# A change to a kernel

A Trainium2 kernel in raw Bass. Each change is traced through the code before it is run; then its result is given, and at the end why.

## The inputs

The reference program's inputs, by name, type and shape:

~~~text
x: float32 [1, 2048, 256]
ctx_1024: float32 [1, 1601, 256]
L0_attn_w_qkv: float32 [768, 256]
L0_attn_w_out: float32 [256, 256]
L0_attn_b_out: float32 [256]
L0_xattn_w_cq: float32 [256]
L0_xattn_b_cq: float32 []
L0_xattn_w_c: float32 [256]
L0_xattn_b_c: float32 []
L0_xattn_w_q: float32 [256]
L0_xattn_b_q: float32 []
L0_xattn_W_l: float32 [256, 1024]
L0_xattn_b_l: float32 [256]
L0_ffn_Wm: float32 [256, 256]
L0_ffn_bm: float32 [256]
L0_ffn_expert_emb: float32 [32, 16]
L0_ffn_W1: float32 [16, 32, 128]
L0_ffn_b1: float32 [16, 128]
L0_ffn_W2: float32 [16, 128, 32]
L0_ffn_b2: float32 [16, 32]
L0_ffn_Wo: float32 [256, 256]
L0_ffn_bo: float32 [256]
~~~

## The kernel

This version passes the check below. Parts that the changes do not touch are left out, as marked.

~~~python
from contextlib import ExitStack
import concourse.bass as bass
from concourse import mybir
F32 = mybir.dt.float32
F32R = mybir.dt.float32r
BF16 = mybir.dt.bfloat16
ALU = mybir.AluOpType
ACT = mybir.ActivationFunctionType
AX = mybir.AxisListType
P = 128
T = 2048
D = 256
KD = D // P
NB = T // P
CH = 512
NC = T // CH
BPC = CH // P
LN_EPS = 1e-5
NH, HD = 16, 16
HG = 4
# ... lines 21 to 27 left out
L = 1601
LB = (L + P - 1) // P
LLAST = L - (LB - 1) * P
LPAD = L + L % 2
FH, FD = 8, 32
NE, EI = 16, 128
EG = 4
NEG = NE // EG
NEGBIG = -1e30
# ... lines 37 to 39 left out
def at(i, n=1):
    return bass.ds(i, n)
def fresh(eng, i, top, least=0):
# ... lines 43 to 47 left out
class Chain:
    def __init__(self, eng, sem, base=0):
        self.eng, self.sem, self.base, self.n = eng, sem, base, 0
    def then(self, instruction):
        instruction.then_inc(self.sem, 1)
        self.n += 1
    def wait(self):
        self.eng.wait_ge(self.sem, self.base + self.n)
    def link(self, instruction):
        self.then(instruction)
        self.wait()
class Phase:
# ... lines 60 to 66 left out
    def sb(self, name, shape, dt=F32):
        return self.stack.enter_context(self.nc.sbuf_tensor(f"{self.name}_{name}", shape, dt))
    def ps(self, name, shape, dt=F32):
        return self.stack.enter_context(self.nc.psum_tensor(f"{self.name}_{name}", shape, dt))
    def sem(self, name):
        return self.stack.enter_context(self.nc.semaphore(f"{self.name}_{name}"))
# ... lines 73 to 100 left out
class Turn:
    def __init__(self, ph, name, banks, ident):
        self.banks, self.ident = banks, ident
        self.turned, self.high_done, self.low_done = (
            ph.sem(f"{name}_{n}") for n in ("turned", "high_done", "low_done"))
# ... lines 106 to 115 left out
    def high(self, act, hi, c, k, plain=None):
        n = c * KD + k
        act.wait_ge(self.turned, n + 1)
        if plain is not None:
            act.activation(plain, self.banks[n % 2], ACT.Copy)
        act.activation(hi, self.banks[n % 2], ACT.Copy).then_inc(self.high_done, 1)
# ... lines 122 to 125 left out
def phase_qkv(nc, io, keep):
    with Phase(nc, "qkv") as ph:
        x = ph.sb("x", [P, NB, D])
        w = ph.sb("w", [P, KD, 3 * D])
        wh, wl = ph.sb("wh", [P, KD, 3 * D], F32R), ph.sb("wl", [P, KD, 3 * D], F32R)
        ident = ph.sb("ident", [P, P])
        xh, xl = ph.sb("xh", [P, KD, T], F32R), ph.sb("xl", [P, KD, T], F32R)
        parts = ph.sb("parts", [P, 3, 3, CH], BF16)
        rem = ph.sb("rem", [P, 3, CH])
        banks = ph.ps("banks", [P, 8, CH])
        ln = LayerNorm(ph, "ln")
        turn = Turn(ph, "turn", (banks[:, 0, :], banks[:, 1, :]), ident)
        ident_in, w_in, wh_done, w_split, qk_ready, p1_ready, r1_ready, p2_ready, p3_ready, v_ready, v_out, v_out_act = map(ph.sem, (
            "ident_in", "w_in", "wh_done", "w_split", "qk_ready", "p1_ready", "r1_ready", "p2_ready", "p3_ready", "v_ready", "v_out", "v_out_act"))
        x_in = [ph.sem(f"x_in{c}") for c in range(NC)]
        stored = [ph.sem(f"stored{n}") for n in range(3)]
# ... lines 142 to 197 left out
        def _(act):
            def first(n):
# ... lines 200 to 203 left out
            def second(n):
                act.wait_ge(r1_ready, n + 1)
                act.activation(parts[:, n % 3, 1, :], rem[:, n % 3, :], ACT.Copy).then_inc(p2_ready, 1)
            def high(c):
                for k in range(KD):
                    turn.high(act, xh[:, k, tokens(c)], c, k)
# ... lines 210 to 259 left out
def ring_items(steps, tiles, ahead, lag):
    ns, wait = len(steps), 6
# ... lines 262 to 272 left out
    before = with_rows([(0, u) for u in range(ahead)])
# ... lines 274 to 286 left out
def phase_attention(nc, io, keep):
    with Phase(nc, "att") as ph:
        qst, kst = ph.sb("qst", [P, NH * T], BF16), ph.sb("kst", [P, NH * T], BF16)
        vg = ph.sb("vg", [P, NB, HG, 32])
        prob = ph.sb("prob", [P, 3, HG, CH])
# ... lines 292 to 302 left out
        banks = ph.ps("banks", [P, 8, CH])
        S, O, RING = 0, 4, (5, 6, 7)
# ... lines 305 to 316 left out
        before, plan = ring_items(steps, tiles, AHEAD, LAG)
        last_plan = [[[item for item in slot if not item[1]] for slot in step] for step in plan]
        flat = lambda p: [item for step in p for slot in step for item in slot]
# ... lines 320 to 328 left out
        CHAIN = 4
# ... lines 330 to 468 left out
        def _(dve):
# ... lines 470 to 475 left out
            def split_maxima(r, qc, reduced):
                chain = Chain(dve, chain_s, (r * NC + qc) * CHAIN)
# ... lines 478 to 494 left out
            def scale_output(g, qc, bank, n):
                dve.wait_ge(ring_read, FIRST + g * ITEMS + n)
                turned = banks[:, bank, :].rearrange("p (b h d) -> p b h d", b=BPC, h=HG)
                dve.reciprocal(rden[:, :, :], turned[:, :, :, HD]).then_inc(rden_ready, 1)
                dve.wait_ge(rden_ready, g * NC + qc + 1)
                return dve.tensor_tensor(keep["attn"][:, qc * BPC:(qc + 1) * BPC, at(g * (HG * HD), HG * HD)]
                                         .rearrange("p b (h d) -> p b h d", h=HG), turned[:, :, :, 0:HD],
                                         rden[:, :, :].unsqueeze(3).broadcast_to([P, BPC, HG, HD]), ALU.mult)
# ... lines 503 to 537 left out
def phase_projection(nc, io, keep):
    x1, cn, cT, ch, cl = (keep[n] for n in ("x1", "cn", "cT", "ch", "cl"))
    with Phase(nc, "proj") as ph:
        w, bias, ident = ph.sb("w", [P, KD, D]), ph.sb("bias", [P, D]), ph.sb("ident", [P, P])
        wh, wl = ph.sb("wh", [P, KD, D], F32R), ph.sb("wl", [P, KD, D], F32R)
        ah, al = ph.sb("ah", [P, KD, T], F32R), ph.sb("al", [P, KD, T], F32R)
        banks = ph.ps("banks", [P, 8, CH])
# ... lines 545 to 547 left out
        w_in, x_in, wh_done, w_split, xb_done, o_ready, o_added = map(ph.sem, (
# ... lines 549 to 557 left out
        def _(pool):
            pool.wait_ge(x_in, 32)
            for b in range(NB):
                pool.tensor_tensor(x1[:, b, :], x1[:, b, :], bias[:, :], ALU.add).then_inc(xb_done, 1)
        @block.vector
        def _(dve):
            dve.wait_ge(w_in, 32)
            dve.tensor_copy(wh[:, :, :], w[:, :, :]).then_inc(wh_done, 1)
            dve.wait_ge(wh_done, 1)
            dve.tensor_tensor(wl[:, :, :], w[:, :, :], wh[:, :, :], ALU.subtract).then_inc(w_split, 1)
# ... lines 568 to 575 left out
            for c in range(NC):
                for b in range(c * BPC, (c + 1) * BPC):
                    dve.wait_ge(o_ready, b + 1)
                    dve.wait_ge(xb_done, b + 1)
                    dve.tensor_tensor(x1[:, b, :], banks[:, 4 + b % 2, 0:D], x1[:, b, :], ALU.add).then_inc(o_added, 1)
# ... lines 581 to 606 left out
        def _(pe):
# ... lines 608 to 624 left out
            pe.wait_ge(w_split, 1)
# ... lines 626 to 632 left out
def phase_cross(nc, io, keep):
    cT = keep["cT"]
    with Phase(nc, "cross") as ph:
# ... lines 636 to 640 left out
        prob, total, rtotal = ph.sb("prob", [P, L]), ph.sb("total", [P, NB]), ph.sb("rtotal", [P, NB])
        pTh, pTl = ph.sb("pTh", [P, LB, P], F32R), ph.sb("pTl", [P, LB, P], F32R)
        banks = ph.ps("banks", [P, 8, CH])
        S, R, O = 0, 4, 6
        GROUPS = [list(range(t, min(t + 4, LB))) for t in range(0, LB, 4)]
        NGR = len(GROUPS)
        rows = lambda t: P if t < LB - 1 else LLAST
        in_, q_in, split_s, split_done, cw_s, cw_ready, s_ready, nm_ready, exp_done, turned, high_done, low_done, \
            o_ready, r_ready, o_done, qT_split = map(ph.sem, (
# ... lines 650 to 661 left out
        def _(pool):
# ... lines 663 to 666 left out
            pool.tensor_tensor(ql[:, 0:LB - 1, :], q[:, 0:LB - 1, :], qh[:, 0:LB - 1, :], ALU.subtract).then_inc(split_done, 1)
            pool.tensor_tensor(ql[0:LLAST, LB - 1, :], q[0:LLAST, LB - 1, :], qh[0:LLAST, LB - 1, :],
                               ALU.subtract).then_inc(split_done, 1)
        @block.vector
        def _(dve):
            def weigh(i, first=False):
                for k in range(KD):
                    dve.tensor_scalar(cw[:, k, :], cT[:, k, at(i * P, P)], wcol[:, 0, k:k + 1], wcol[:, 1, k:k + 1],
                                      ALU.mult, ALU.add).then_inc(cw_s, 1)
# ... lines 676 to 678 left out
                dve.tensor_tensor(cwl[:, :, :], cw[:, :, :], cwh[:, :, :], ALU.subtract).then_inc(cw_ready, 1)
            def maximum(i):
                dve.wait_ge(s_ready, i + 1)
                dve.tensor_reduce(keep["nmax"][:, at(i)], banks[:, S:S + 4, :].rearrange("p b c -> p (b c)")[:, 0:L],
                                  AX.X, ALU.max, negate=True).then_inc(nm_ready, 1)
            def low(i):
                for g, ts in enumerate(GROUPS):
                    dve.wait_ge(high_done, i * NGR + g + 1)
                    r = rows(ts[-1])
                    dve.tensor_tensor(pTl[0:r, ts[0]:ts[-1] + 1, :], banks[0:r, R + g % 2, 0:len(ts) * P]
                                      .rearrange("p (t c) -> p t c", c=P), pTh[0:r, ts[0]:ts[-1] + 1, :],
                                      ALU.subtract).then_inc(low_done, 1)
            def normalise(i):
                dve.reciprocal(rtotal[:, at(i)], total[:, at(i)]).then_inc(r_ready, 1)
                dve.wait_ge(r_ready, i + 1)
                dve.wait_ge(o_ready, i + 1)
                dve.tensor_scalar(keep["c2q"][:, at(i), :].rearrange("p a d -> p (a d)"), banks[:, O, 0:D],
                                  rtotal[:, at(i)], None, ALU.mult).then_inc(o_done, 1)
# ... lines 697 to 701 left out
            dve.tensor_tensor(qTl[:, :, :], qT[:, :, :], qTh[:, :, :], ALU.subtract).then_inc(qT_split, 1)
# ... lines 703 to 715 left out
        def _(act):
            def exponent(i):
                act.wait_ge(nm_ready, i + 1)
                act.activation(prob[:, :], banks[:, S:S + 4, :].rearrange("p b c -> p (b c)")[:, 0:L], ACT.Exp,
                               bias=keep["nmax"][:, at(i)], accum_out=total[:, at(i)]).then_inc(exp_done, 1)
            def high(i):
                for g, ts in enumerate(GROUPS):
                    act.wait_ge(turned, i * NGR + g + 1)
                    r = rows(ts[-1])
                    act.activation(pTh[0:r, ts[0]:ts[-1] + 1, :], banks[0:r, R + g % 2, 0:len(ts) * P]
                                   .rearrange("p (t c) -> p t c", c=P), ACT.Copy).then_inc(high_done, 1)
# ... lines 727 to 732 left out
        def _(pe):
# ... lines 734 to 744 left out
            def turn(i, g, first=False):
# ... lines 746 to 752 left out
                last.then_inc(turned, 1)
            def attend(i):
                pe.wait_ge(low_done, (i + 1) * NGR)
                pe.wait_ge(o_done, FREE + i)
                split_product(pe, banks[:, O, 0:D], [(pTh[0:rows(t), t, :], pTl[0:rows(t), t, :], qh[0:rows(t), t, :],
                                                      ql[0:rows(t), t, :]) for t in range(LB)]).then_inc(o_ready, 1)
# ... lines 759 to 776 left out
def phase_fuse(nc, io, keep):
    x1, cn, cT, ch, cl, c2q = (keep[n] for n in ("x1", "cn", "cT", "ch", "cl", "c2q"))
    with Phase(nc, "fuse") as ph:
        ident, ones = ph.sb("ident", [P, P]), ph.sb("ones", [P, P])
        w = ph.sb("w", [P, 4 * KD, D])
        wh, wl = ph.sb("wh", [P, 3 * KD, D], F32R), ph.sb("wl", [P, 3 * KD, D], F32R)
        bias, wc, bs = ph.sb("bias", [P, D]), ph.sb("wc", [P, D]), ph.sb("bs", [P, 3])
        junk, rowc = ph.sb("junk", [P, D]), ph.sb("rowc", [P, NB])
        smax, e = ph.sb("smax", [P, NB]), ph.sb("e", [P, NB])
        one = ph.sb("one", [P, 8])
# ... lines 787 to 790 left out
        banks = ph.ps("banks", [P, 8, CH])
# ... lines 792 to 794 left out
        in_, chain_s, w_split, xb_done, mul_done, mh_done, ml_done, z_ready, z_added, sm, sm_e, sm_pe, w_fused = map(ph.sem, (
# ... lines 796 to 800 left out
        def _(sp):
            sp.dma_start(wc[:, :], io["w_c"].partition_broadcast(P)).then_inc(in_, 16)
            for n, name in enumerate(("b_c", "b_q", "b_cq")):
                sp.dma_start(bs[:, n:n + 1], io[name].partition_broadcast(P)).then_inc(in_, 16)
# ... lines 805 to 807 left out
            sp.dma_start(bias[:, :], io["b_l"].partition_broadcast(P)).then_inc(in_, 16)
        @block.gpsimd
        def _(pool):
            pool.wait_ge(in_, 128)
            for b in range(NB):
                pool.tensor_tensor(x1[:, b, :], x1[:, b, :], bias[:, :], ALU.add).then_inc(xb_done, 1)
        @block.vector
        def _(dve):
            chain = Chain(dve, chain_s)
            dve.wait_ge(in_, 128)
            for b in range(NB):
                if b:
                    chain.wait()
                chain.then(dve.tensor_tensor_reduce(junk[:, :], cn[:, b, :], wc[:, :], 1.0, 0.0, ALU.mult, ALU.add,
                                                    rowc[:, b:b + 1]))
            chain.wait()
# ... lines 824 to 826 left out
            dve.tensor_reduce(one[:, 0:1], smax[:, :], AX.X, ALU.max).then_inc(sm, 1)
            low_parts = slice(KD, 3 * KD)
            chain.link(dve.tensor_copy(wh[:, low_parts, :], w[:, low_parts, :]))
            dve.tensor_tensor(wl[:, low_parts, :], w[:, low_parts, :], wh[:, low_parts, :], ALU.subtract).then_inc(w_split, 1)
            dve.wait_ge(sm_pe, 1)
            dve.tensor_reduce(one[0:1, 1:2], banks[0:1, SM, 0:P], AX.X, ALU.max, negate=True).then_inc(sm, 1)
# ... lines 833 to 837 left out
            dve.tensor_scalar(q2c[0:1, :], banks[0:1, SM + 1, 0:D], one[0:1, 4:5], None, ALU.mult).then_inc(sm, 1)
# ... lines 839 to 843 left out
            chain.wait()
            chain.link(dve.tensor_copy(wh[:, 0:KD, :], w[:, 0:KD, :]))
            dve.tensor_tensor(wl[:, 0:KD, :], w[:, 0:KD, :], wh[:, 0:KD, :], ALU.subtract).then_inc(w_fused, 1)
            def low_q(c):
                for k in range(KD):
# ... lines 849 to 852 left out
                    dve.tensor_tensor(mul[:, k, :], turn_q.banks[n % 2], cT[:, k, tokens(c)], ALU.mult).then_inc(mul_done, 1)
                    turn_q.low(dve, qTh[:, c % 2, k, :], qTl[:, c % 2, k, :], c, k)
                for k in range(KD):
                    dve.wait_ge(mh_done, c * KD + k + 1)
                    dve.tensor_tensor(ml[:, c % 2, k, :], mul[:, k, :], mh[:, c % 2, k, :], ALU.subtract).then_inc(ml_done, 1)
            def low_n(c):
                for k in range(KD):
                    turn_n.low(dve, keep["nh"][:, k, tokens(c)], keep["nl"][:, k, tokens(c)], c, k)
            low_q(0)
            for c in range(NC):
                if c + 1 < NC:
                    low_q(c + 1)
                for b in range(c * BPC, (c + 1) * BPC):
                    dve.wait_ge(z_ready, b + 1)
                    dve.wait_ge(xb_done, b + 1)
                    dve.tensor_tensor(x1[:, b, :], banks[:, 4 + b % 2, 0:D], x1[:, b, :], ALU.add).then_inc(z_added, 1)
# ... lines 869 to 875 left out
        def _(act):
            act.wait_ge(sm, 3)
            act.activation(e[:, :], smax[:, :], ACT.Exp, bias=one[:, 2:3], accum_out=one[:, 3:4]).then_inc(sm_e, 1)
            def high_q(c):
                for k in range(KD):
                    if c >= 2:
                        act.wait_ge(z_ready, (c - 1) * BPC)
                    turn_q.high(act, qTh[:, c % 2, k, :], c, k)
                for k in range(KD):
                    act.wait_ge(mul_done, c * KD + k + 1)
                    act.activation(mh[:, c % 2, k, :], mul[:, k, :], ACT.Copy).then_inc(mh_done, 1)
            def high_n(c):
                for k in range(KD):
                    turn_n.high(act, keep["nh"][:, k, tokens(c)], c, k)
# ... lines 890 to 898 left out
        def _(pe):
# ... lines 900 to 906 left out
            for b in range(NB):
                last = pe.matmul(banks[0:1, SM + 1, 0:D], e[:, b:b + 1], cn[:, b, :], start=b == 0, stop=b == NB - 1)
# ... lines 909 to 920 left out
            def fuse(c):
                pe.wait_ge(ml_done, (c + 1) * KD)
                pe.wait_ge(turn_q.low_done, (c + 1) * KD)
                if c == 0:
                    pe.wait_ge(w_split, 1)
                    pe.wait_ge(w_fused, 1)
                for b in range(c * BPC, (c + 1) * BPC):
# ... lines 928 to 930 left out
                    terms = [(ch[:, k, tok], cl[:, k, tok], wh[:, k, :], wl[:, k, :]) for k in range(KD)]
                    terms += [(qTh[:, c % 2, k, own], qTl[:, c % 2, k, own], wh[:, KD + k, :], wl[:, KD + k, :])
                              for k in range(KD)]
                    terms += [(mh[:, c % 2, k, own], ml[:, c % 2, k, own], wh[:, 2 * KD + k, :], wl[:, 2 * KD + k, :])
                              for k in range(KD)]
                    split_product(pe, banks[:, 4 + b % 2, 0:D], terms).then_inc(z_ready, 1)
# ... lines 937 to 942 left out
                    turn_norm(c - 1)
            turn_norm(NC - 1)
def phase_route(nc, io, keep):
    nh, nl, stack, wT = (keep[n] for n in ("nh", "nl", "stack", "wT"))
    with Phase(nc, "route") as ph:
        ident, identb = ph.sb("ident", [P, P]), ph.sb("identb", [P, P], BF16)
        w, wh, wl = ph.sb("w", [P, KD, D]), ph.sb("wh", [P, KD, D], F32R), ph.sb("wl", [P, KD, D], F32R)
        HE = FH * NE
        gw, gh, gl = ph.sb("gw", [P, HE // 2]), ph.sb("gh", [P, HE // 2], F32R), ph.sb("gl", [P, HE // 2], F32R)
# ... lines 952 to 975 stand in the diff
                    for h in range(4):
                        sp.dma_start(stack[rows * FD:(rows + 1) * FD, n, h, :].bitcast(F32),
                                     src[h * FD:(h + 1) * FD, n % 2, :].bitcast(F32))\
# ... lines 979 to 1052 stand in the diff
                    act.activation(wT[:, c * 2 + q // 2, q % 2, :], src, ACT.Copy).then_inc(copied, 1)
# ... lines 1054 to 1060 stand in the diff
                    n = c * KD + k
                    if n >= 2:
                        pe.wait_ge(tl_done, n - 1)
                    feat = slice(k * P, (k + 1) * P)
                    split_product(pe, banks[:, X + n % 2, :], [(wh[:, j, feat], wl[:, j, feat], nh[:, j, tokens(c)],
                                                                nl[:, j, tokens(c)]) for j in range(KD)]).then_inc(h_ready, 1)
            def gate(c):
                pe.wait_ge(tl_done, (c + 1) * KD)
                for b in range(BPC):
                    for k in range(KD):
                        tok, at_ = slice(b * P, (b + 1) * P), b * P + k * (HE // 2)
                        last = split_product(pe, banks[:, GB + c % 2, at_:at_ + HE // 2],
# ... lines 1073 to 1079 stand in the diff
                    dst = banks[0:96, TB + q // 2, :].bitcast(BF16)
                    for b in range(BPC):
                        last = pe.transpose(dst[:, (q % 2) * CH + b * P:(q % 2) * CH + (b + 1) * P],
# ... lines 1083 to 1092 stand in the diff
    acc = keep["v"][:, 0:8, :].rearrange("p (q h c) d -> p q h (c d)", q=2, h=2)
    prod = keep["v"][:, 8:16, :].rearrange("p (q h c) d -> p q h (c d)", q=2, h=2)
    hid0 = keep["attn"][:, :, :].rearrange("p (e h c) d -> p e h (c d)", e=EG, h=2)
    high, low = (a[:, :, :].rearrange("p k t -> p (k t)") for a in (nh, nl))
    R = KD * NC
# ... lines 1098 to 1122 stand in the diff
        def back(r, j, by):
            return (r, j - by) if j >= by else (r - 1, j - by + NHALF)
        def pair_of(x):
            return x % 3
        def earlier_tiles(x):
            last = x - 3 if x >= 3 else max(y for y in range(NX) if pair_of(y) == x) - NX
            return last + 1
        def wait_from(eng, sem, value, r):
            if not isinstance(r, int) or value > 0:
# ... lines 1132 to 1142 stand in the diff
                             x2[:, c * BPC:(c + 1) * BPC, :]).then_inc(stored, 16)
# ... lines 1144 to 1151 stand in the diff
                q = n // NEG
                pool.wait_ge(prod_ready, r * NHALF + 2 * n + 2)
                if n % NEG >= 2:
                    pool.wait_ge(added, r * 6 + 3 * q + n % NEG - 1)
                pool.tensor_tensor(acc[:, q, :, :], acc[:, q, :, :], prod[:, n % 2, :, :], ALU.add).then_inc(added, 1)
            with pool.Fori(0, R) as r:
                for n in range(NST):
                    if n % NEG:
                        add(r, n)
        @block.tensor
        def _(pe):
            def first(r, n, e):
                x = n * EG + e
                wait_from(pe, gelu_done, r * NX + earlier_tiles(x), r)
                g = n % NEG
                for h in range(2):
                    last = pe.matmul(banks[:, A + 2 * pair_of(x) + h, :], w1[:, g * EG + e, :],
                                     stack[0:96, at(r), 2 * (n // NEG) + h, :].rearrange("p a t -> p (a t)"), start=True, stop=True)
                last.then_inc(a_ready, 1)
            def widen(r, i, combined_before=None):
                n, h = i // 2, i % 2
                wait_from(pe, wide_copied, r * NHALF + i, r)
                if combined_before is not None:
                    pe.wait_ge(comb_out, combined_before)
                pe.matmul(banks[:, W, :], spread_w[:, h * NEG + n % NEG, :],
                          wT[:, at(r), n // NEG, :].rearrange("p a t -> p (a t)"), start=True, stop=True).then_inc(wide_ready, 1)
            def second(r, i):
                n, h = i // 2, i % 2
                if h == 0:
                    pe.wait_ge(gelu_done, r * NX + (n + 1) * EG)
                wait_from(pe, prod_ready, r * NHALF + i, r)
                for e in range(EG):
                    last = pe.matmul(banks[32 * e:32 * e + 32, B, :], w2[:, (n % NEG) * EG + e, :],
                                     hid[n % 2][:, e, h, :], start=True, stop=True)
                last.then_inc(b_ready, 1)
            def combine(r, q, copied):
                pe.wait_ge(added, r * 6 + 3 * q + 3)
                pe.wait_ge(wide_copied, copied)
                for h in range(2):
                    hh = 2 * q + h
                    last = pe.matmul(banks[32 * hh:32 * hh + 32, W, :], sum_w[:, :], acc[:, q, h, :], start=True, stop=True)
                last.then_inc(sum_ready, 1)
            def round_(loop, lone=False):
                for j in range(NHALF):
                    r = fresh(pe, loop, R - 1, 1)
                    for e in range(2):
                        first(r, j // 2, 2 * (j % 2) + e)
                    combined_before = None
                    if j == COMBINE[0]:
                        combine(r, 0, r * NHALF + j - 1)
                        combined_before = 2 * r + 1
                    if j == COMBINE[1] and not lone:
                        combine(r - 1, 1, r * NHALF + j - 1)
                        combined_before = 2 * r
                    if j >= 2 or not lone:
# ... lines 1207 to 1215 stand in the diff
            second(R - 1, NHALF - 2)
            widen(R - 1, NHALF - 1)
# ... lines 1218 to 1224 stand in the diff
                terms = []
                for k in range(KD):
                    own = at(((b // BPC) * KD + k) * CH + (b % BPC) * P, P)
                    terms.append((high[:, own], low[:, own], woh[:, k, :], wol[:, k, :]))
                split_product(pe, banks[:, A + b % 2, 0:D], terms).then_inc(out_ready, 1)
        @block.scalar
        def _(act):
            def gelu(r, n, e):
                x = n * EG + e
                act.wait_ge(a_ready, r * NX + x + 1)
                if e == 0:
                    wait_from(act, b_ready, r * NHALF + 2 * n - 2, r)
                pair = A + 2 * pair_of(x)
# ... lines 1238 to 1244 stand in the diff
            with act.Fori(1, R) as r:
                for n in range(NST):
                    for e in range(EG):
                        gelu(r, n, e)
        @block.vector
        def _(dve):
            def copy_wide(r, i):
                dve.wait_ge(wide_ready, r * NHALF + i + 1)
                wait_from(dve, prod_ready, r * NHALF + i - 3, r)
                dve.tensor_copy(wide[:, (i // 2) % 2, i % 2, :], banks[:, W, :]).then_inc(wide_copied, 1)
            def weigh(r, i):
                n, h = i // 2, i % 2
                q, g = n // NEG, n % NEG
                dve.wait_ge(wide_copied, r * NHALF + i + 1)
                if h == 0:
                    if g == 0:
                        wait_from(dve, sum_ready, 2 * r + q - 1, r)
                    elif g < 3:
                        wait_from(dve, added, r * 6 + 3 * q, r)
                    else:
                        dve.wait_ge(added, r * 6 + 3 * q + 1)
                dst = acc[:, q] if g == 0 else prod[:, n % 2]
                dve.wait_ge(b_ready, r * NHALF + i + 1)
                dve.scalar_tensor_tensor(out=dst[:, h, :], in0=banks[:, B, :], scalar=b2[:, g:g + 1],
                                         in1=wide[:, n % 2, h, :], op0=ALU.add, op1=ALU.mult).then_inc(prod_ready, 1)
            def copy_combined(r, q):
                dve.wait_ge(sum_ready, 2 * r + q + 1)
                wait_from(dve, comb_low, 2 * r + q, r)
                rows = slice(64 * q, 64 * q + 64)
                dve.tensor_copy(combined[rows, :], banks[rows, W, :]).then_inc(comb_out, 1)
            def split_combined(r, q):
                rows, own = slice(64 * q, 64 * q + 64), at(r * CH, CH)
                dve.wait_ge(comb_out, 2 * r + q + 1)
                dve.tensor_copy(high[rows, own], combined[rows, :]).then_inc(comb_high, 1)
                dve.wait_ge(comb_high, 2 * r + q + 1)
                dve.tensor_tensor(low[rows, own], combined[rows, :], high[rows, own], ALU.subtract).then_inc(comb_low, 1)
            def round_(loop, lone=False):
                for j in range(NHALF):
                    r = fresh(dve, loop, R - 1, 1)
                    now = None
                    if j == COMBINE[0]:
                        now = (r, 0)
                    if j == COMBINE[1] and not lone:
                        now = (r - 1, 1)
                    if now:
                        copy_combined(*now)
                    if j >= 2 or not lone:
                        weigh(*back(r, j, 2))
                    if j >= 1 or not lone:
# ... lines 1294 to 1309 stand in the diff
            weigh(R - 1, NHALF - 2)
            copy_wide(R - 1, NHALF - 1)
            weigh(R - 1, NHALF - 1)
            copy_combined(R - 1, 1)
            split_combined(R - 1, 1)
            for b in range(NB):
                dve.wait_ge(out_ready, b + 1)
                dve.wait_ge(x_ready, b + 1)
                dve.tensor_tensor(x2[:, b, :], banks[:, A + b % 2, 0:D], x2[:, b, :], ALU.add).then_inc(out_added, 1)
# ... lines 1319 to 1325 left out
def program(nc, io, stop_after=99):
    keep = {}
    with ExitStack() as stack:
        def sb(name, shape, dt=F32):
            keep[name] = stack.enter_context(nc.sbuf_tensor("keep_" + name, shape, dt))
        for name in ("v", "attn"):
            sb(name, [P, NB, D])
        phase_qkv(nc, io, keep)
        phase_attention(nc, io, keep)
        keep["cn"], keep["c2q"] = keep["v"], keep["attn"]
        sb("x1", [P, NB, D])
        sb("ch", [P, KD, T], F32R)
        sb("cl", [P, KD, T], F32R)
        keep["nh"], keep["nl"] = keep["ch"], keep["cl"]
        with ExitStack() as inner:
            keep["cT"] = inner.enter_context(nc.sbuf_tensor("keep_cT", [P, KD, T], F32))
            keep["nmax"] = inner.enter_context(nc.sbuf_tensor("keep_nmax", [P, NB], F32))
            phase_projection(nc, io, keep)
            phase_cross(nc, io, keep)
# ... lines 1345 to 1350 stand in the diff
    import numpy as np
    g = {k: np.asarray(v) for k, v in inputs.items()}
    c = np.ascontiguousarray
    a = {"x": g["x"][0], "ctx": g["ctx_1024"][0], "ctxT": g["ctx_1024"][0].T,
         "wqkvT": g["L0_attn_w_qkv"].T, "ident": np.eye(P, dtype=np.float32)}
    a["ones"] = np.ones((P, P), np.float32)
    a["ctxT"] = np.pad(a["ctxT"], ((0, 0), (0, LPAD - L)))
    a["woutT"], a["b_out"] = g["L0_attn_w_out"].T, g["L0_attn_b_out"]
    a["wlT"], a["b_l"] = g["L0_xattn_W_l"].T, g["L0_xattn_b_l"]
# ... lines 1360 to 1366 left out
    a["wm"], a["bm"], a["wo"], a["bo"] = f("Wm"), f("bm").reshape(KD, P).T, f("Wo"), f("bo")
    gate = np.zeros((4, FD, 4, NE), np.float32)
    for h in range(4):
        gate[h, :, h, :] = f("expert_emb")
    a["gate"] = gate.reshape(P, 4 * NE)
    a["iota"] = np.tile(np.arange(NE, 0, -1, dtype=np.float32), (P, 1))
    a["w1"] = np.tile(f("W1").transpose(1, 0, 2).reshape(FD, NE * EI), (3, 1))
    a["b1"], a["w2"] = f("b1").T, f("W2").transpose(1, 0, 2)
    a["b2"] = f("b2").reshape(NEG, EG * FD).T
    a["sum_w"] = np.tile(np.eye(FD, dtype=np.float32), (EG, 1))
    spread = np.zeros((3, 2, NE, 2, NEG, EG, FD), np.float32)
    for h in range(2):
        for e in range(NE):
            spread[:, h, e, h, e // EG, e % EG, :] = 1.0
    a["spread_w"] = spread.reshape(96, 2 * NEG, P)
    future = np.triu(np.full((P, P), NEGBIG, np.float32), 1)
    a["mask_qk"], a["mask_kq"] = future, future.T
    return {k: c(v) for k, v in a.items()}
SCRATCH = {"qk_parts": ((2, 3, D, T), BF16)}
def declare(nc, arrays):
    from concourse import mybir as _mybir
    io = {}
    for name, a in arrays.items():
        io[name] = nc.dram_tensor(f"in_{name}", a.shape, _mybir.dt.from_np(a.dtype), kind="ExternalInput").ap()
    for name, (shape, dt) in SCRATCH.items():
        io[name] = nc.dram_tensor(f"scratch_{name}", shape, dt, kind="Internal").ap()
    io["out"] = nc.dram_tensor("out", (T, D), F32, kind="ExternalOutput").ap()
    return io
def kernel(**inputs):
# ... lines 1396 to 1399 left out
    io = declare(nc, arrays)
    program(nc, io)
    r = _run(nc, [{f"in_{k}": v for k, v in arrays.items()}], core_ids=[0])
    return r.results[0]["out"].reshape(1, T, D)
~~~

## The check

Each version is built for the chip and then run in the instruction-level simulator with its race detector on. The run must end, and the outputs must be finite and agree with the reference within bounds. A version can fail by a data race, a semaphore race, a deadlock, NaN or inf, wrong values, a read of memory that it has not written, or a refusal by the build. The simulator fills memory that was never written with NaN and refuses most reads of bytes that still belong to an earlier tile.

## Change 1, to the kernel above

~~~diff
--- before.py
+++ after.py
@@ -952,24 +952,41 @@
         bcol, iota = ph.sb("bcol", [P, KD]), ph.sb("iota", [P, NE])
         th, tl = ph.sb("th", [P, 2, CH], F32R), ph.sb("tl", [P, 2, CH], F32R)
         G = BPC * FH
-        row = {n: ph.sb(n, [P, G, NE]) for n in ("shifted", "expd", "prob", "eq", "cand", "first", "rest", "second", "wgt", "rem")}
+        row = {n: ph.sb(n, [P, G, NE]) for n in ("wgt", "rem")}
+        rows = keep["attn"][:, :, :].rearrange("p b d -> p (b d)").rearrange("p (n g e) -> p n g e", g=G, e=NE)
+        row.update((n, rows[:, i, :, :]) for i, n in enumerate(("shifted", "expd", "eq", "cand", "first", "rest", "second", "chosen")))
         col = {n: ph.sb(n, [P, G]) for n in ("max", "sum", "rsum", "top", "pick")}
+        free = keep["v"][:, :, :].rearrange("p b d -> p (b d)")
+        w1f = free[0:96, 0:NE * EI]
+        wof = free[:, NE * EI:NE * EI + KD * D].rearrange("p (k d) -> p k d", k=KD)
         parts = ph.sb("parts", [P, BPC, FH // 2, 3, 2 * NE], BF16)
         banks = ph.ps("banks", [P, 8, CH])
         X, GB, TB = 0, 2, 4
-        in_, chain_s, w_split, h_ready, th_done, tl_done, stacked0, stacked1, g_ready, shifted, expd, w1_done, rem_done, \
-            w2_done, w3_done, turned, copied, identb_in = map(ph.sem, (
-                "in", "dve_chain", "w_split", "h_ready", "th_done", "tl_done", "stacked0", "stacked1", "g_ready", "shifted",
-                "expd", "w1_done", "rem_done", "w2_done", "w3_done", "turned", "copied", "identb_in"))
+        in_, chain0, chain1, w_high, w_split, h_ready, th_done, tl_done, stacked0, stacked1, g_ready, shifted, expd, weighed, \
+            rem_done, p1_done, p2_done, p3_done, turned, copied, identb_in, ffn_in, ffn_split = map(ph.sem, (
+                "in", "chain0", "chain1", "w_high", "w_split", "h_ready", "th_done", "tl_done", "stacked0", "stacked1",
+                "g_ready", "shifted", "expd", "weighed", "rem_done", "p1_done", "p2_done", "p3_done", "turned", "copied",
+                "identb_in", "ffn_in", "ffn_split"))
         stacked = (stacked0, stacked1)
+        HB = BPC // 2
+        def half(a, x):
+            return a[:, x * (G // 2):(x + 1) * (G // 2)]
+        def wide(name, x):
+            return half(row[name], x).rearrange("p (b q h) e -> p b q (h e)", b=HB, q=FH // 2)
+        def part(x, n):
+            return parts[:, x * HB:(x + 1) * HB, :, n, :]
         block = ph.stack.enter_context(nc.Block())
         @block.sync
         def _(sp):
             for dst, name in ((ident, "ident"), (gw, "gate"), (bcol, "bm"), (iota, "iota")):
                 sp.dma_start(dst[:, :], io[name]).then_inc(in_, 16)
             sp.dma_start(w[:, :, :], io["wm"].rearrange("(k p) f -> p k f", p=P)).then_inc(in_, 16)
+            for dst, name in ((w1f, "w1"), (keep["b1"][:, :], "b1"), (keep["b2"][:, :], "b2"), (keep["sum_w"][:, :], "sum_w"),
+                              (keep["w2"][:, :, :], "w2")):
+                sp.dma_start(dst, io[name]).then_inc(ffn_in, 16)
+            sp.dma_start(keep["bias"][:, :], io["bo"].partition_broadcast(P)).then_inc(ffn_in, 16)
+            sp.dma_start(wof, io["wo"].rearrange("(k p) f -> p k f", p=P)).then_inc(ffn_in, 16)
             for n in range(KD * NC):
-                c, k = n // KD, n % KD
                 sp.wait_ge(th_done, n + 1)
                 sp.wait_ge(tl_done, n + 1)
                 for rows, src in enumerate((th, tl, th)):
@@ -979,74 +996,118 @@
                             .then_inc(stacked[n % 2], 16)
             for s in stacked:
                 sp.wait_ge(s, 12 * 16 * KD * NC // 2)
+            sp.wait_ge(ffn_in, 112)
         @block.gpsimd
         def _(pool):
             pool.dma_start(identb[:, :], io["ident"]).then_inc(identb_in, 16)
+            pool.dma_start(keep["spread_w"][:, :, :], io["spread_w"]).then_inc(identb_in, 16)
+            def remainders(c):
+                for x in range(2):
+                    pool.wait_ge(p1_done, 2 * c + x + 1)
+                    if c >= 1:
+                        pool.wait_ge(p2_done, 2 * c + x - 1)
+                        pool.wait_ge(p3_done, 2 * c + x - 1)
+                    pool.tensor_tensor(wide("rem", x), wide("wgt", x), part(x, 0), ALU.subtract).then_inc(rem_done, 1)
+                for x in range(2):
+                    pool.wait_ge(p2_done, 2 * c + x + 1)
+                    pool.tensor_tensor(part(x, 2), wide("rem", x), part(x, 1), ALU.subtract).then_inc(p3_done, 1)
+            w1, flat = keep["w1"], "p e i -> p (e i)"
+            pool.wait_ge(ffn_in, 112)
+            pool.tensor_copy(w1[:, :, :].rearrange(flat), w1f).then_inc(ffn_split, 1)
+            pool.tensor_copy(keep["woh"][:, :, :], wof).then_inc(ffn_split, 1)
+            pool.wait_ge(ffn_split, 2)
+            pool.tensor_tensor(w1[64:96, :, :].rearrange(flat), w1f[64:96, :], w1[64:96, :, :].rearrange(flat),
+                               ALU.subtract).then_inc(ffn_split, 1)
+            pool.wait_ge(ffn_split, 3)
+            pool.tensor_tensor(keep["wol"][:, :, :], wof, keep["woh"][:, :, :], ALU.subtract).then_inc(ffn_split, 1)
+            for c in range(NC):
+                remainders(c)
+            pool.wait_ge(identb_in, 32)
+            pool.wait_ge(ffn_split, 4)
         @block.vector
         def _(dve):
-            chain = Chain(dve, chain_s)
             dve.wait_ge(in_, 80)
-            chain.then(dve.tensor_copy(wh[:, :, :], w[:, :, :]))
-            chain.link(dve.tensor_copy(gh[:, :], gw[:, :]))
+            dve.tensor_copy(wh[:, :, :], w[:, :, :]).then_inc(w_high, 1)
+            dve.tensor_copy(gh[:, :], gw[:, :]).then_inc(w_high, 1)
+            dve.wait_ge(w_high, 2)
             dve.tensor_tensor(wl[:, :, :], w[:, :, :], wh[:, :, :], ALU.subtract).then_inc(w_split, 1)
             dve.tensor_tensor(gl[:, :], gw[:, :], gh[:, :], ALU.subtract).then_inc(w_split, 1)
-            def spread(a):
-                return a[:, :].unsqueeze(2).broadcast_to([P, G, NE])
-            def pick(probs, out):
-                chain.link(dve.tensor_reduce(col["top"][:, :], probs[:, :, :], AX.X, ALU.max))
-                chain.link(dve.tensor_tensor(row["eq"][:, :, :], probs[:, :, :], spread(col["top"]), ALU.is_equal))
-                chain.link(dve.tensor_tensor(row["cand"][:, :, :], row["eq"][:, :, :],
-                                             iota[:, :].unsqueeze(1).broadcast_to([P, G, NE]), ALU.mult))
-                chain.link(dve.tensor_reduce(col["pick"][:, :], row["cand"][:, :, :], AX.X, ALU.max))
-                chain.link(dve.tensor_tensor(out[:, :, :], row["cand"][:, :, :], spread(col["pick"]), ALU.is_equal))
+            chains = (Chain(dve, chain0), Chain(dve, chain1))
+            indices = iota[:, :].unsqueeze(1).broadcast_to([P, G // 2, NE])
+            spread = lambda name, x: half(col[name], x).unsqueeze(2).broadcast_to([P, G // 2, NE])
+            def link(do):
+                for x, chain in enumerate(chains):
+                    if chain.n:
+                        chain.wait()
+                    chain.then(do(x))
+            def largest(out, of):
+                link(lambda x: dve.tensor_reduce(half(col[out], x), half(row[of], x), AX.X, ALU.max))
+            def pick_first(out):
+                largest("pick", "cand")
+                link(lambda x: dve.tensor_tensor(half(row[out], x), half(row["cand"], x), spread("pick", x), ALU.is_equal))
             def pair(n):
                 dve.wait_ge(th_done, n + 1)
                 dve.scalar_tensor_tensor(out=tl[:, n % 2, :], in0=banks[:, X + n % 2, :], scalar=bcol[:, n % KD:n % KD + 1],
                                          in1=th[:, n % 2, :], op0=ALU.add, op1=ALU.subtract).then_inc(tl_done, 1)
-            for c in range(NC):
-                for k in range(KD):
-                    pair(c * KD + k)
+            for k in range(KD):
+                pair(k)
+            for c in range(NC):
                 gates = banks[:, GB + c % 2, :].rearrange("p (g e) -> p g e", e=NE)
                 dve.wait_ge(g_ready, c + 1)
-                chain.link(dve.tensor_reduce(col["max"][:, :], gates, AX.X, ALU.max))
-                dve.tensor_tensor(row["shifted"][:, :, :], gates, spread(col["max"]), ALU.subtract).then_inc(shifted, 1)
-                dve.wait_ge(expd, c + 1)
-                chain.link(dve.tensor_reduce(col["sum"][:, :], row["expd"][:, :, :], AX.X, ALU.add))
-                chain.link(dve.reciprocal(col["rsum"][:, :], col["sum"][:, :]))
-                chain.link(dve.tensor_tensor(row["prob"][:, :, :], row["expd"][:, :, :], spread(col["rsum"]), ALU.mult))
-                pick(row["prob"], row["first"])
-                chain.link(dve.scalar_tensor_tensor(out=row["rest"][:, :, :], in0=row["first"][:, :, :], scalar=-2.0,
-                                                    in1=row["prob"][:, :, :], op0=ALU.mult, op1=ALU.add))
-                pick(row["rest"], row["second"])
-                chain.link(dve.tensor_tensor(row["first"][:, :, :], row["first"][:, :, :], row["second"][:, :, :], ALU.add))
-                if c >= 1:
-                    dve.wait_ge(rem_done, c)
-                dve.tensor_tensor(row["wgt"][:, :, :], row["first"][:, :, :], row["prob"][:, :, :], ALU.mult).then_inc(w1_done, 1)
-                dve.wait_ge(w2_done, 2 * c + 1)
-                wide = lambda n: row[n][:, :, :].rearrange("p (b q h) e -> p b q (h e)", b=BPC, q=FH // 2)
-                dve.tensor_tensor(wide("rem"), wide("wgt"), parts[:, :, :, 0, :], ALU.subtract).then_inc(rem_done, 1)
-                dve.wait_ge(w2_done, 2 * c + 2)
-                dve.tensor_tensor(parts[:, :, :, 2, :], wide("rem"), parts[:, :, :, 1, :], ALU.subtract).then_inc(w3_done, 1)
+                link(lambda x: dve.tensor_reduce(half(col["max"], x), half(gates, x), AX.X, ALU.max))
+                for x in range(2):
+                    chains[x].wait()
+                    dve.tensor_tensor(half(row["shifted"], x), half(gates, x), spread("max", x), ALU.subtract).then_inc(shifted, 1)
+                dve.wait_ge(shifted, 2 * c + 2)
+                link(lambda x: dve.scalar_tensor_tensor(out=half(row["cand"], x), in0=half(row["shifted"], x), scalar=0.0,
+                                                        in1=indices, op0=ALU.is_equal, op1=ALU.mult))
+                pick_first("first")
+                link(lambda x: dve.scalar_tensor_tensor(out=half(row["rest"], x), in0=half(row["first"], x), scalar=NEGBIG,
+                                                        in1=half(row["shifted"], x), op0=ALU.mult, op1=ALU.add))
+                largest("top", "rest")
+                if c + 1 < NC:
+                    for k in range(KD):
+                        pair((c + 1) * KD + k)
+                link(lambda x: dve.tensor_tensor(half(row["eq"], x), half(row["rest"], x), spread("top", x), ALU.is_equal))
+                link(lambda x: dve.tensor_tensor(half(row["cand"], x), half(row["eq"], x), indices, ALU.mult))
+                pick_first("second")
+                dve.wait_ge(expd, 2 * c + 2)
+                link(lambda x: dve.tensor_reduce(half(col["sum"], x), half(row["expd"], x), AX.X, ALU.add))
+                link(lambda x: dve.tensor_tensor(half(row["chosen"], x), half(row["first"], x), half(row["second"], x), ALU.add))
+                link(lambda x: dve.reciprocal(half(col["rsum"], x), half(col["sum"], x)))
+                link(lambda x: dve.tensor_tensor(half(row["chosen"], x), half(row["chosen"], x), half(row["expd"], x), ALU.mult))
+                for x in range(2):
+                    chains[x].wait()
+                    if c >= 1:
+                        dve.wait_ge(rem_done, 2 * c + x - 1)
+                    dve.tensor_tensor(half(row["wgt"], x), half(row["chosen"], x), spread("rsum", x), ALU.mult).then_inc(weighed, 1)
         @block.scalar
         def _(act):
+            def high(n):
+                act.wait_ge(h_ready, n + 1)
+                if n >= 2:
+                    act.wait_ge(stacked[n % 2], 12 * 16 * (n // 2))
+                    act.wait_ge(g_ready, (n - 2) // KD + 1)
+                act.activation(th[:, n % 2, :], banks[:, X + n % 2, :], ACT.Identity,
+                               bias=bcol[:, n % KD:n % KD + 1]).then_inc(th_done, 1)
             act.wait_ge(in_, 80)
-            for c in range(NC):
-                for k in range(KD):
-                    n = c * KD + k
-                    act.wait_ge(h_ready, n + 1)
-                    if n >= 2:
-                        act.wait_ge(stacked[n % 2], 12 * 16 * (n // 2))
-                        act.wait_ge(g_ready, (n - 2) // KD + 1)
-                    act.activation(th[:, n % 2, :], banks[:, X + n % 2, :], ACT.Identity, bias=bcol[:, k:k + 1]).then_inc(th_done, 1)
-                act.wait_ge(shifted, c + 1)
-                act.activation(row["expd"][:, :, :], row["shifted"][:, :, :], ACT.Exp).then_inc(expd, 1)
-                wide = lambda n: row[n][:, :, :].rearrange("p (b q h) e -> p b q (h e)", b=BPC, q=FH // 2)
-                act.wait_ge(w1_done, c + 1)
-                if c >= 1:
-                    act.wait_ge(turned, c)
-                act.activation(parts[:, :, :, 0, :], wide("wgt"), ACT.Copy).then_inc(w2_done, 1)
-                act.wait_ge(rem_done, c + 1)
-                act.activation(parts[:, :, :, 1, :], wide("rem"), ACT.Copy).then_inc(w2_done, 1)
+            for k in range(KD):
+                high(k)
+            for c in range(NC):
+                for x in range(2):
+                    act.wait_ge(shifted, 2 * c + x + 1)
+                    act.activation(half(row["expd"], x), half(row["shifted"], x), ACT.Exp).then_inc(expd, 1)
+                if c + 1 < NC:
+                    for k in range(KD):
+                        high((c + 1) * KD + k)
+                for x in range(2):
+                    act.wait_ge(weighed, 2 * c + x + 1)
+                    if c >= 1:
+                        act.wait_ge(turned, c)
+                    act.activation(part(x, 0), wide("wgt", x), ACT.Copy).then_inc(p1_done, 1)
+                for x in range(2):
+                    act.wait_ge(rem_done, 2 * c + x + 1)
+                    act.activation(part(x, 1), wide("rem", x), ACT.Copy).then_inc(p2_done, 1)
                 act.wait_ge(turned, c + 1)
                 for q in range(FH // 2):
                     src = banks[0:96, TB + q // 2, :].bitcast(BF16)[:, (q % 2) * CH:(q % 2 + 1) * CH]
@@ -1054,7 +1115,7 @@
         @block.tensor
         def _(pe):
             pe.wait_ge(in_, 80)
-            pe.wait_ge(identb_in, 16)
+            pe.wait_ge(identb_in, 32)
             pe.wait_ge(w_split, 2)
             def product(c):
                 for k in range(KD):
@@ -1073,7 +1134,7 @@
                                              [(th[:, k, tok], tl[:, k, tok], gh[:, :], gl[:, :])])
                 last.then_inc(g_ready, 1)
             def turn(c):
-                pe.wait_ge(w3_done, c + 1)
+                pe.wait_ge(p3_done, 2 * c + 2)
                 if c >= 1:
                     pe.wait_ge(copied, c * (FH // 2))
                 for q in range(FH // 2):
@@ -1083,10 +1144,13 @@
                                             parts[:, b, q, :, :].rearrange("p a e -> p (a e)"), identb[:, :])
                 last.then_inc(turned, 1)
             product(0)
-            for c in range(NC):
-                gate(c)
+            gate(0)
+            product(1)
+            for c in range(NC):
                 if c + 1 < NC:
-                    product(c + 1)
+                    gate(c + 1)
+                if c + 2 < NC:
+                    product(c + 2)
                 turn(c)
 def phase_experts(nc, io, keep):
     nh, nl, stack, wT, x2 = (keep[n] for n in ("nh", "nl", "stack", "wT", "x1"))
@@ -1098,25 +1162,19 @@
     NST = 2 * NEG
     NX = NST * EG
     with Phase(nc, "ffn") as ph:
-        w1 = ph.sb("w1", [96, NE, EI], F32R)
-        w2 = ph.sb("w2", [P, NE, FD])
-        b1, b2 = ph.sb("b1", [P, NE]), ph.sb("b2", [P, NEG])
-        spread_w = ph.sb("spread_w", [96, 2 * NEG, P], BF16)
-        sum_w = ph.sb("sum_w", [P, FD])
-        wo, woh, wol = ph.sb("wo", [P, KD, D]), ph.sb("woh", [P, KD, D], F32R), ph.sb("wol", [P, KD, D], F32R)
-        bias = ph.sb("bias", [P, D])
+        w1, w2, b1, b2, spread_w, sum_w, woh, wol, bias = (keep[n] for n in (
+            "w1", "w2", "b1", "b2", "spread_w", "sum_w", "woh", "wol", "bias"))
         hid1 = ph.sb("hid1", [P, EG, 2, CH])
         hid = (hid0, hid1)
         wide = ph.sb("wide", [P, 2, 2, CH])
-        w1f = wide[0:96, :, :, :].rearrange("p a h c -> p (a h c)")
         banks = ph.ps("banks", [P, 8, CH])
         combined = ph.sb("combined", [P, CH])
         A, B, W = 0, 6, 7
-        in_, wo_in, w1_split, w1_ready, wo_split, a_ready, gelu_done, b_ready, wide_ready, wide_copied, prod_ready, \
-            added, sum_ready, comb_out, comb_high, comb_low, x_ready, out_ready, out_added, stored, spread_in = map(ph.sem, (
-                "in", "wo_in", "w1_split", "w1_ready", "wo_split", "a_ready", "gelu_done", "b_ready", "wide_ready",
+        a_ready, gelu_done, b_ready, wide_ready, wide_copied, prod_ready, \
+            added, sum_ready, comb_out, comb_high, comb_low, x_ready, out_ready, out_added, stored = map(ph.sem, (
+                "a_ready", "gelu_done", "b_ready", "wide_ready",
                 "wide_copied", "prod_ready", "added", "sum_ready", "comb_out", "comb_high", "comb_low", "x_ready", "out_ready",
-                "out_added", "stored", "spread_in"))
+                "out_added", "stored"))
         block = ph.stack.enter_context(nc.Block())
         NHALF = 2 * NST
         COMBINE = (13, 5)
@@ -1132,11 +1190,6 @@
                 eng.wait_ge(sem, value)
         @block.sync
         def _(sp):
-            for dst, name in ((w1f, "w1"), (b1[:, :], "b1"), (b2[:, :], "b2"), (sum_w[:, :], "sum_w")):
-                sp.dma_start(dst, io[name]).then_inc(in_, 16)
-            sp.dma_start(w2[:, :, :], io["w2"]).then_inc(in_, 16)
-            sp.dma_start(bias[:, :], io["bo"].partition_broadcast(P)).then_inc(wo_in, 16)
-            sp.dma_start(wo[:, :, :], io["wo"].rearrange("(k p) f -> p k f", p=P)).then_inc(wo_in, 16)
             for c in range(NC):
                 sp.wait_ge(out_added, (c + 1) * BPC)
                 sp.dma_start(io["out"][c * CH:(c + 1) * CH, :].rearrange("(b p) d -> p b d", p=P),
@@ -1144,8 +1197,6 @@
             sp.wait_ge(stored, 16 * NC)
         @block.gpsimd
         def _(pool):
-            pool.dma_start(spread_w[:, :, :], io["spread_w"]).then_inc(spread_in, 16)
-            pool.wait_ge(wo_in, 32)
             for b in range(NB):
                 pool.tensor_tensor(x2[:, b, :], x2[:, b, :], bias[:, :], ALU.add).then_inc(x_ready, 1)
             def add(r, n):
@@ -1207,9 +1258,6 @@
                         second(*back(r, j, 2))
                     if j >= 1 or not lone:
                         widen(*back(r, j, 1), combined_before)
-            pe.wait_ge(in_, 80)
-            pe.wait_ge(spread_in, 16)
-            pe.wait_ge(w1_ready, 1)
             round_(0, lone=True)
             with pe.Fori(1, R) as r:
                 round_(r)
@@ -1218,7 +1266,6 @@
             second(R - 1, NHALF - 1)
             combine(R - 1, 1, R * NHALF)
             pe.wait_ge(comb_low, 2 * R)
-            pe.wait_ge(wo_split, 2)
             for b in range(NB):
                 if b >= 2:
                     pe.wait_ge(out_added, b - 1)
@@ -1238,7 +1285,6 @@
                 ex = (n % NEG) * EG + e
                 act.activation(hid[n % 2][:, e, :, :], banks[:, pair:pair + 2, :], ACT.Gelu,
                                bias=b1[:, ex:ex + 1]).then_inc(gelu_done, 1)
-            act.wait_ge(in_, 80)
             for n in range(NST):
                 for e in range(EG):
                     gelu(0, n, e)
@@ -1294,16 +1340,6 @@
                         copy_wide(*back(r, j, 1))
                     if now:
                         split_combined(*now)
-            dve.wait_ge(in_, 80)
-            dve.tensor_copy(w1[:, :, :].rearrange("p e i -> p (e i)"), w1f).then_inc(w1_split, 1)
-            dve.wait_ge(w1_split, 1)
-            dve.tensor_tensor(w1[64:96, :, :].rearrange("p e i -> p (e i)"), w1f[64:96, :],
-                              w1[64:96, :, :].rearrange("p e i -> p (e i)"), ALU.subtract).then_inc(w1_ready, 1)
-            dve.wait_ge(w1_ready, 1)
-            dve.wait_ge(wo_in, 32)
-            dve.tensor_copy(woh[:, :, :], wo[:, :, :]).then_inc(wo_split, 1)
-            dve.wait_ge(wo_split, 1)
-            dve.tensor_tensor(wol[:, :, :], wo[:, :, :], woh[:, :, :], ALU.subtract).then_inc(wo_split, 1)
             round_(0, lone=True)
             with dve.Fori(1, R) as r:
                 round_(r)
@@ -1345,6 +1381,10 @@
             phase_fuse(nc, io, keep)
         sb("stack", [96, KD * NC, 4, CH], F32R)
         sb("wT", [96, KD * NC, 2, CH], BF16)
+        for name, shape, dt in (("w1", [96, NE, EI], F32R), ("w2", [P, NE, FD], F32), ("b1", [P, NE], F32), ("b2", [P, NEG], F32),
+                                ("spread_w", [96, 2 * NEG, P], BF16), ("sum_w", [P, FD], F32), ("woh", [P, KD, D], F32R),
+                                ("wol", [P, KD, D], F32R), ("bias", [P, D], F32)):
+            sb(name, shape, dt)
         phase_route(nc, io, keep)
         phase_experts(nc, io, keep)
 def host_inputs(inputs):
~~~

### Trace

1. Hunks in order.
 - Route setup: eight [P, 32, 16] row buffers become views of `keep["attn"]`; `w1f` and `wof` become views of `keep["v"]`; new semaphores; helpers `half`, `wide`, `part`.
 - Route sync: seven DMAs on `ffn_in`.
 - Route pool: `spread_w` DMA, splits of w1 and wo, `remainders`.
 - Route vector: two half chains, selection on shifted logits, `pair` moved one chunk ahead.
 - Route scalar: halved Exp and parts, `high` one chunk ahead.
 - Route tensor: waits 32 and `2 * c + 2`; `gate` and `product` run earlier (banks X 0-1, GB 2-3, TB 4-5).
 - Experts: weights come from `keep`; their loads, splits and waits go.
 - program: nine new `keep` tensors.

2. Views. `attn` has 16*256 = 4096 floats per partition; 8 * 32 * 16 = 4096, so indices 0..7 fit exactly. `v` also has 4096; w1f takes 0..2047 and wof 2048..2559, disjoint. Does anything still need these bytes? They are cn and c2q, last named in fuse, whose block has ended. In experts, `acc`, `prod` and `hid0` reuse them in a later block. Inside `sp`, `for rows, src in enumerate(...)` makes `rows` local there, so the outer view is unharmed; the removed `c, k` are not named in the printed DMA lines. Closed.

3. Space, per partition.
 - Keep: v, attn, x1, ch, cl at 16384 each = 81920; stack 8*4*512*4 = 65536; wT 16384; together 163840.
 - New keep: w1 8192, w2 2048, b1 64, b2 16, spread_w 2048, sum_w 128, woh 2048, wol 2048, bias 1024 = 17616.
 - Experts: hid1 16384, wide 8192, combined 2048 = 26624. Sum 208080.
 - Usable by the Trainium skill's SBUF page: about 208 KiB, so about 4,800 remain. The old experts phase held the same tensors plus `wo` at 2048, so the peak falls.
 - Route: ident 512, identb 256, w/wh/wl 6144, gw/gh/gl 768, bcol and iota 72, th/tl 8192, wgt and rem 4096, cols 640, parts 3072 = 23752. Sum 205208. It fits.

4. Loads. `ffn_in` gets five DMAs from the list, then bias and wo: 7*16 = 112, the value waited on by pool and sync. Shapes: in_w1 is [96, 2048] against w1f; b1 [128, 16]; b2 [128, 4]; sum_w [128, 32]; w2 [128, 16, 32]. All agree. `identb_in` gets two casting DMAs issued from gpsimd, 32, waited by pe and pool. Casting belongs to that queue.

5. Pool splits. Copies into w1 and woh raise `ffn_split` to 2; `pool.wait_ge(ffn_split, 2)` precedes the in-place `w1[64:96]` subtraction (3); wait 3; wol (4); final wait 4. Is an F32R result from gpsimd legal? `phase_cross` writes F32R `ql` by `pool.tensor_tensor`, and the Trainium skill lists tensor_copy for that engine; it does not speak of an F32R result from it. All operands are SBUF, and both inputs of the slice start at partition 64. One residual doubt, no contrary line.

6. Removed expert waits: `in_`, `spread_in`, `w1_split`, `w1_ready`, `wo_in`, `wo_split`. Their writers now finish in route: sync waits 112, pool waits 32 and 4 before the block ends. The expert bodies read `w1`, `bias` and the rest under the keep names. No leftover reference to `wo`, `w1f` or `in_` is printed. Closed.

7. Tensor order: product(0), gate(0), product(1), then gate(1), product(2), turn(0), and so on. gate(0) waits tl_done 2, from the two pairs before the vector loop. product(1) n=2 waits tl_done 1, n=3 waits 2. gate(1) waits tl_done 4: vector in c=0 runs pair(2), pair(3) after `largest("top", "rest")`, needing th_done 3 and 4. Scalar does high(2), high(3) after Exp of c=0, which needs shifted 1 and 2, already issued by vector. high(2) needs stacked0 192 (twelve DMAs of n=0) and g_ready 1. No cycle. Middle c=1: gate(2) waits 6, pairs 4 and 5; high(4) needs g_ready 2, from gate(1). Before that scalar needs turned 1: turn(0) follows product(2), whose waits are tl_done 3 and 4. Last c=3: no gate or product, only turn(3), which waits p3_done 8. Closed.

8. Could gate(c+2) overwrite bank GB + c%2 while vector reads it? gate(2) waits tl_done 6, made by vector in c=1, after it waited shifted 2 in c=0; both reads of gates(0) are complete then. X banks: product n waits tl_done n-1, and `pair` waits th_done, so neither reader overlaps the write. TB: turn(c) waits copied 4c. Closed.

9. Half chains. The Trainium skill's Vector page warns that the drain does not make a read-after-write safe, so each edge needs a wait. `link` waits the half's own chain before each op, and every op stays inside its half: columns x*16..x*16+15. `shifted` is outside the chain, but `dve.wait_ge(shifted, 2 * c + 2)` precedes its readers. The `shifted` op itself follows `chains[x].wait()`. The counter rises 14 per chunk, 56 in all.

10. The weighing op is also outside the chain. May `chosen` or `rsum` be rewritten at c+1 while it reads? Vector waits `expd` 2(c+1)+2 first; scalar issues those Exps only after waiting weighed 2c+1 and 2c+2 in chunk c. So the read is complete. The same waits protect `expd`: both its vector readers precede weighed through the chain. `shifted` at c+1 is written after vector waited expd 2c+2, so Exp has read it. Closed.

11. wgt, rem and parts. For c=1, x=0 vector waits rem_done 1; pool raised it after p1_done 1, so both readers of wgt half 0 are done. x=1 waits 2. Pool writes rem half 0 after p2_done 1 and p3_done 1, both readers of the old half. part(x, 0) is written after turned c. part(x, 2): pool waits p2_done 2c+x+1, and scalar had waited turned c earlier, so the transposes are done. Pool's own read of rem is ordered by p2_done, which itself waited rem_done. Pool issues rem for both halves before waiting p2_done, matching scalar's order: no deadlock. Shapes: 16 groups = 2*4*2, giving [P, 2, 4, 32] on both sides.

12. th and tl. high(n) waits DMAs of n-2 and the gate that read it; that gate waited tl_done, so `pair` has read th. tl(n) is written only after th_done n+1, so its old readers are done too.

13. Values. shifted is exactly 0 at the maximum; iota times equality and the maximum index pick the first maximum. `rest` adds -1e30 at that element: finite. The final weight is (first + second) * exp / sum, the old formula reordered. All eight views are written before being read: expd after wait, chosen before its product. No NaN source appears.

14. Nothing certain or possible on a schedule was found. The riskiest access is the c+1 rewrite of `chosen`, outside its chain; `dve.wait_ge(expd, 2 * c + 2)` closes it through scalar's weighed waits. The remaining doubt is gpsimd's F32R copy. The forecast is a pass.

Verdict before the run: it passes the check (chance of passing: 85 in 100).

### Result

The version passed the check.

## Why change 1 passed

A near version failed with a data race:

~~~text
RaceCondition: Serialization hazard (Pool instruction with Q7 core 0 reading SBUF partitions 64-79 then Pool instruction with Q7 core 4 reading SBUF partitions 64-79): the earlier instruction is Pool instruction #50 and engine Pool is only synchronized with Pool instructions through #49 when the current instruction issues; two Q7 cores both reading, or both writing, the same 16 SBUF partitions at the same time can corrupt data and hang the Pool engine (seen on trn2 hardware). Make the Pool engine wait for the earlier instruction's completion before it issues the current one.
Earlier instruction:
[cut]
~~~

From that version to this one:

~~~diff
--- before.py
+++ after.py
@@ -1019,4 +1019,5 @@
             pool.tensor_tensor(w1[64:96, :, :].rearrange(flat), w1f[64:96, :], w1[64:96, :, :].rearrange(flat),
                                ALU.subtract).then_inc(ffn_split, 1)
+            pool.wait_ge(ffn_split, 3)
             pool.tensor_tensor(keep["wol"][:, :, :], wof, keep["woh"][:, :, :], ALU.subtract).then_inc(ffn_split, 1)
             for c in range(NC):
~~~

The fragile place is the pool queue in the route phase. The subtraction on `w1[64:96, :, :]` reads operands starting at partition 64. Pool cores are counted from the operand's start partition, so core 0 serves partitions 64-79 there. The next instruction, writing `keep["wol"][:, :, :]`, starts at partition 0, so core 4 serves partitions 64-79.

No data passes between the two: they read and write different bytes. `pool.wait_ge(ffn_split, 3)` still matters, because it holds the second instruction until the first has completed.

The near version lacks exactly that line. Its message names core 0 and then core 4 reading partitions 64-79, with Pool synchronized only through #49 when #50 is the earlier one. #50 is likely the `w1[64:96]` subtraction. `pool.wait_ge(ffn_split, 2)` stands before that subtraction and covers the switch from start 0 to start 64; the missing wait covers the switch back. The later `remainders` operands start at partition 0 again, so the map does not change after `wol`.

The deciding rule, that two cores must not both read, or both write, the same 16 partitions at once, comes from the message. The Trainium skill's GPSIMD page adds that consecutive Pool instructions are not a barrier between cores. The pass itself settles nothing about the chip.

The trace in hindsight. The forecast was right. The deciding hazard was only half met: step 5 lists "wait 3; wol (4)" and notes that the slice's inputs "start at partition 64", but gives no reason for the wait and never sets core 0 against core 4. Step 14 names the rewrite of `chosen` as the riskiest access; its closure through `expd` and `weighed` holds, yet the near version shows that the tighter spot was on pool. Recounted totals hold: 208080 and 205208 bytes, and 14 links per chunk. Step 5 takes `ql` in `phase_cross` as F32R, though its declaration is left out. The result settles the F32R doubt for build and simulator; the chip is not run.

To carry over. When work moved to the pool queue mixes operands starting at partition 64 with operands starting at 0, check for a completion wait at each switch of start, even where the instructions share no bytes.
